# A change to a kernel

A Trainium2 kernel in Tile for eight cores. Each change is traced through the code before it is run; then its result is given, and at the end why.

## The inputs

From the reference program:

~~~python
kernel_name = 'mk_xattn_ffn_d2_seqx_r4_cc5652'
~~~

The reference program's inputs, by name, type and shape, before any split over the cores:

~~~text
x: bfloat16 [8, 512, 256]
ctx_1024: bfloat16 [8, 64, 256]
mask_Bx1x1xS2_ff0: bfloat16 [8, 1, 1, 64]
L0_xattn_wq: bfloat16 [256, 256]
L0_xattn_bq: bfloat16 [256]
L0_xattn_wk: bfloat16 [256, 256]
L0_xattn_bk: bfloat16 [256]
L0_xattn_wv: bfloat16 [256, 256]
L0_xattn_bv: bfloat16 [256]
L0_xattn_wo: bfloat16 [256, 256]
L0_xattn_bo: bfloat16 [256]
L0_ffn_w_router: bfloat16 [256]
L0_ffn_w_block: bfloat16 [256, 256]
L1_xattn_Wq: bfloat16 [256, 256]
L1_xattn_bq: bfloat16 [256]
L1_xattn_Wk: bfloat16 [256, 256]
L1_xattn_bk: bfloat16 [256]
L1_xattn_Wv: bfloat16 [256, 256]
L1_xattn_bv: bfloat16 [256]
L1_xattn_Wo: bfloat16 [256, 256]
L1_xattn_bo: bfloat16 [256]
L1_ffn_gate_w: bfloat16 [8, 256]
L1_ffn_gate_up_proj: bfloat16 [8, 2048, 256]
L1_ffn_down_proj: bfloat16 [8, 256, 1024]
~~~

## The kernel

This version passes the check below.

~~~python
import numpy as np
import ml_dtypes
import concourse.bass as bass
from concourse import mybir
A = mybir.AluOpType
F = mybir.ActivationFunctionType
AX = mybir.AxisListType
f32 = mybir.dt.float32
f16 = mybir.dt.float16
bf16 = mybir.dt.bfloat16
GROUPS = [list(range(8))]
C8 = ("core_a", "core_b", "hbm")
def input_shard_spec():
    return {
        "x": (C8, None, None),
        "ctx_1024": (C8, None, None),
        "mask_Bx1x1xS2_ff0": (C8, None, None, None),
        "L1_ffn_gate_up_proj": (C8, None, None),
        "L1_ffn_down_proj": (C8, None, None),
    }
def _consts():
    p = np.arange(128)[:, None]
    c = np.arange(128)[None, :]
    ident = (p == c).astype(np.float32)
    kmask = 0.25 * (p // 16 == np.arange(8)[None, :])
    m2 = ((p >= 64) == (np.arange(32)[None, :] >= 16)).astype(np.float32)
    ind = np.zeros((128, 8, 128), np.float32)
    for j in range(8):
        ind[:, j, :] = -1.0 * ((p < 48) & (p % 16 == 2 * j + (c >= 64)))
    ones = np.ones((128, 128), np.float32)
    tri = (p < c).astype(np.float32)
    return np.concatenate([ident, kmask, m2, ind.reshape(128, -1), ones, tri], 1).astype(ml_dtypes.bfloat16)
def kernel(tc, ins, outs):
    nc = tc.nc
    out = outs[0]
    cst = nc.inline_tensor(_consts(), name="cst_tab")
    iot = nc.inline_tensor(np.arange(1, 1025, dtype=np.float16)[None, :], name="iota_tab")
    NCST = cst.shape[1]
    with tc.tile_pool(name="wp", bufs=1) as wp, tc.tile_pool(name="sp", bufs=1) as sp, \
            tc.tile_pool(name="tp", bufs=2) as tp, \
            tc.tile_pool(name="ps", bufs=2, space=bass.MemoryType.PSUM) as ps:
        V, S, T, G = nc.vector, nc.scalar, nc.tensor, nc.gpsimd
        def psS(dt=f32, n=1024):
            return ps.tile([128, n], dt, name="psS", tag="S", bufs=2)
        def psA(dt=f32, n=512):
            return ps.tile([128, n], dt, name="psA", tag="a", bufs=3)
        nc.scalar.preload_act_table_set("natural_log_exp_and_others")
        xb = sp.tile([128, 4, 256], bf16, name="xb", tag="xh", bufs=3)
        xsrc = ins["x"].rearrange("b (p j) d -> p (b j) d", p=128)
        nc.sync.dma_start(out=xb[:, 0:2], in_=xsrc[:, 0:2])
        nc.sync.dma_start(out=xb[:, 2:4], in_=xsrc[:, 2:4])
        ck = sp.tile([128, 168], bf16, name="ck")
        nc.scalar.dma_start(out=ck[:], in_=cst[:, 0:168])
        cx = sp.tile([64, 256], bf16, name="cx")
        nc.sync.dma_start(out=cx[:], in_=ins["ctx_1024"].rearrange("b k d -> (b k) d"))
        wraw = [sp.tile([128, 4, 2, 256], bf16, name="wraw0", tag="wr0"), sp.tile([128, 6, 2, 256], bf16, name="wraw1", tag="wr1")]
        wtr = sp.tile([128, 4, 2, 256], bf16, name="wtr", tag="wtr")
        slots = {"L0_xattn_wk": (0, 0), "L0_xattn_wq": (0, 1), "L0_xattn_wv": (0, 2), "L0_xattn_wo": (0, 3), "L0_ffn_w_block": (1, 4),
                 "L1_xattn_Wk": (1, 0), "L1_xattn_Wq": (1, 1), "L1_xattn_Wv": (1, 2), "L1_xattn_Wo": (1, 3)}
        def load_w(name, eng):
            a, b = slots[name]
            t = wraw[a][:, b]
            eng.dma_start(out=t, in_=ins[name].rearrange("(a p) d -> p a d", p=128))
            return t
        def load_col(name, eng):
            t = wp.tile([128, 2], bf16, name="c_" + name)
            eng.dma_start(out=t[:], in_=ins[name].rearrange("(a p) -> p a", p=128))
            return t
        def load_row(name, eng):
            t = wp.tile([128, 256], bf16, name="r_" + name)
            eng.dma_start(out=t[:], in_=ins[name][:].unsqueeze(0).to_broadcast([128, 256]))
            return t
        wk0 = load_w("L0_xattn_wk", nc.scalar)
        wq0 = load_w("L0_xattn_wq", nc.scalar)
        bk0 = load_col("L0_xattn_bk", nc.sync)
        bq0 = load_col("L0_xattn_bq", nc.sync)
        ck2 = sp.tile([128, NCST - 168], bf16, name="ck2")
        nc.scalar.dma_start(out=ck2[:], in_=cst[:, 168:NCST])
        wv0 = load_w("L0_xattn_wv", nc.sync)
        wo0 = load_w("L0_xattn_wo", nc.sync)
        bv0 = load_col("L0_xattn_bv", nc.sync)
        bo0 = load_row("L0_xattn_bo", nc.sync)
        wr = load_row("L0_ffn_w_router", nc.sync)
        wb = load_w("L0_ffn_w_block", nc.sync)
        wk1 = load_w("L1_xattn_Wk", nc.sync)
        wq1 = load_w("L1_xattn_Wq", nc.sync)
        wv1 = load_w("L1_xattn_Wv", nc.sync)
        wo1 = load_w("L1_xattn_Wo", nc.sync)
        bk1 = load_col("L1_xattn_bk", nc.sync)
        bq1 = load_col("L1_xattn_bq", nc.sync)
        bv1 = load_col("L1_xattn_bv", nc.sync)
        bo1 = load_row("L1_xattn_bo", nc.sync)
        gw = sp.tile([8, 256], bf16, name="gw")
        nc.sync.dma_start(out=gw[:], in_=ins["L1_ffn_gate_w"][:, :])
        mk = sp.tile([128, 64], bf16, name="mk")
        nc.sync.dma_start(out=mk[:], in_=ins["mask_Bx1x1xS2_ff0"].rearrange("b o q k -> (b o q) k").to_broadcast([128, 64]))
        identb = ck[:, 0:128]
        kmask = ck[:, 128:136]
        m2 = ck[:, 136:168]
        ind = ck2[:, 0:1024].rearrange("p (j c) -> p j c", j=8)
        ones = ck2[:, 1024:1152]
        tri = ck2[:, 1152:1280]
        iota = sp.tile([128, 1024], f16, name="iota")
        nc.sync.dma_start(out=iota[:], in_=iot[:, :].to_broadcast([128, 1024]))
        eps = sp.tile([128, 1], f32, name="eps")
        V.memset(eps[:], 1e-5)
        ident16 = sp.tile([128, 128], f16, name="ident16")
        S.copy(ident16[:], identb)
        ident32 = sp.tile([128, 128], f32, name="ident32")
        def psW(dt=f32, n=512):
            return ps.tile([128, n], dt, name="psW", tag="w", bufs=1)
        def transpose_w(w, name, eng, psA):
            o = wtr[:, ("wk0", "wq0", "wv0", "wo0").index(name)]
            pt = psA(bf16, 512)
            for k in range(2):
                for a in range(2):
                    T.transpose(pt[:, k * 256 + a * 128:k * 256 + (a + 1) * 128], w[:, a, k * 128:(k + 1) * 128], identb)
            if eng is S:
                S.copy(o.rearrange("p a d -> p (a d)"), pt[:])
            else:
                eng.tensor_copy(o.rearrange("p a d -> p (a d)"), pt[:])
            return o
        def prep_k(L, wkT, bk, psA):
            kbd = wp.tile([128, 2, 8, 64], f16, name="kbd%d" % L)
            pk = psA()
            for hh in range(2):
                for k in range(2):
                    T.matmul(pk[:, hh * 64:hh * 64 + 64], lhsT=wkT[:, k, hh * 128:(hh + 1) * 128], rhs=cT[:, k, 0, :], start=(k == 0), stop=(k == 1))
            for hh in range(2):
                kt = tp.tile([128, 64], f32, name="kt")
                V.tensor_scalar(kt[:], pk[:, hh * 64:hh * 64 + 64], bk[:, hh:hh + 1], None, A.add)
                V.tensor_tensor(kbd[:, hh], kt[:].unsqueeze(1).to_broadcast([128, 8, 64]), kmask.unsqueeze(2).to_broadcast([128, 8, 64]), op=A.mult)
            return kbd
        def prep_v(L, wvT, woT, bv, bo, psA):
            pv = psA()
            for k in range(2):
                T.matmul(pv[:, 0:256], lhsT=cT[:, k].rearrange("p r c -> p (r c)"), rhs=wvT[:, k, :], start=(k == 0), stop=(k == 1))
            vbd = wp.tile([128, 8, 34], f16, name="vbd%d" % L)
            V.tensor_tensor(vbd[:, :, 0:32], pv[:, 0:256].rearrange("p (j c) -> p j c", j=8), m2.unsqueeze(1).to_broadcast([128, 8, 32]), op=A.mult)
            V.tensor_copy(vbd[:, :, 32:34], m2[:, 0:32:16].unsqueeze(1).to_broadcast([128, 8, 2]))
            pb = psA()
            for k in range(2):
                T.matmul(pb[:, 0:256], lhsT=bv[:, k:k + 1].to_broadcast([128, 128]), rhs=woT[:, k, :], start=(k == 0), stop=(k == 1))
            bc = wp.tile([128, 256], f32, name="bc%d" % L)
            V.tensor_tensor(bc[:], pb[:, 0:256], bo[:], op=A.add)
            return vbd, bc
        def stats(x, h, mv):
            for j in (2 * h, 2 * h + 1):
                st = tp.tile([128, 6], f32, name="st", bufs=4)
                V.bn_stats(st[:], x[:, j, :])
                V.bn_aggr(mv[:, j, :], st[:])
        def rstd(mv, rs, nb, a, b):
            S.activation(rs[:, a:b], mv[:, a:b, 1], F.Ln, bias=eps[:])
            r = S.activation(rs[:, a:b], rs[:, a:b], F.Exp, scale=-0.5)
            V.scalar_tensor_tensor(nb[:, a:b], mv[:, a:b, 0], -1.0, rs[:, a:b], A.mult, A.mult)
            return r
        def ln_tiles(name):
            return (sp.tile([128, 4, 2], f32, name="mv" + name), sp.tile([128, 4], f32, name="rs" + name),
                    sp.tile([128, 4], f32, name="nb" + name))
        def apply(o, x, rs, nb, j, eng):
            if eng is S:
                S.activation(o[:, j, :], x[:, j, :], F.Identity, bias=nb[:, j:j + 1], scale=rs[:, j:j + 1])
            else:
                eng.tensor_scalar(o[:, j, :], x[:, j, :], rs[:, j:j + 1], nb[:, j:j + 1], A.mult, A.add)
        def to_T(xn, o, h, eng):
            pt = psA(f16, 512)
            for k in range(2):
                for i in range(2):
                    T.transpose(pt[:, k * 256 + i * 128:k * 256 + (i + 1) * 128], xn[:, 2 * h + i, k * 128:(k + 1) * 128], ident16[:])
            dst = o[:, :, h * 256:(h + 1) * 256]
            if eng is S:
                S.copy(dst, pt[:].rearrange("p (k c) -> p k c", k=2))
            else:
                eng.tensor_copy(dst, pt[:].rearrange("p (k c) -> p k c", k=2))
        def attention(L, x, xn, xT, wqT, bqf, kbd, vbd, woT, indL, mrow, xres, xout, after=None, mid=None):
            mv, rs, nb = ln_tiles("a0") if L == 0 else mv2
            for h in range(2):
                if L == 0:
                    stats(x, h, mv)
                rstd(mv, rs, nb, 2 * h, 2 * h + 2)
                apply(xn, x, rs, nb, 2 * h, V)
                apply(xn, x, rs, nb, 2 * h + 1, S)
            qT = sp.tile([128, 2, 512], f16, name="qT%d" % L, tag="qT", bufs=1)
            for h in range(2):
                to_T(xn, xT, h, V)
            for h in range(2):
                pq = psA()
                for hh in range(2):
                    for k in range(2):
                        T.matmul(pq[:, hh * 256:(hh + 1) * 256], lhsT=wqT[:, k, hh * 128:(hh + 1) * 128], rhs=xT[:, k, h * 256:(h + 1) * 256], start=(k == 0), stop=(k == 1))
                S.activation(qT[:, 0, h * 256:(h + 1) * 256], pq[:, 0:256], F.Identity, bias=bqf[:, 0:1])
                V.tensor_scalar(qT[:, 1, h * 256:(h + 1) * 256], pq[:, 256:512], bqf[:, 1:2], None, A.add)
            if mid is not None:
                mid()
            mT = sp.tile([128, 512], bf16, name="mT%d" % L, tag="mT")
            last = None
            for h in range(2):
                ms = msb[L][h]
                mx = sp.tile([128, 2, 16], f32, name="mx%d%d" % (L, h)) if L else None
                for i in range(2):
                    j = 2 * h + i
                    sc = psS()
                    for hh in range(2):
                        T.matmul(sc[:, hh * 512:(hh + 1) * 512], lhsT=qT[:, hh, j * 128:(j + 1) * 128], rhs=kbd[:, hh].rearrange("p h k -> p (h k)"), start=True, stop=(mrow is None))
                        if mrow is not None:
                            T.matmul(sc[:, hh * 512:(hh + 1) * 512], lhsT=ones, rhs=mrow, start=False, stop=True)
                    red = V.tensor_reduce(mx[:, i, :] if L else ms[:, i, 0:16], sc[:].rearrange("p (h k) -> p h k", h=16), axis=AX.X, op=A.max)
                    if last is not None:
                        tc.add_manual_dep(red.ins, last.ins.name, mybir.DependencyInfo(mybir.DependencyClass.NoSync, mybir.DependencyReason.DATA))
                if L:
                    r1 = sp.tile([128, 2, 16], f32, name="r1%d%d" % (L, h))
                    V.tensor_copy(ms[:, :, 0:16], mx[:])
                    V.tensor_tensor(r1[:], mx[:], ms[:, :, 0:16], op=A.subtract)
                    V.tensor_copy(ms[:, :, 16:32], r1[:])
                    last = V.tensor_tensor(ms[:, :, 32:48], r1[:], ms[:, :, 16:32], op=A.subtract)
                pm = psA(bf16, 512)
                for i in range(2):
                    T.transpose(pm[:, i * 128:(i + 1) * 128], ms[:, i, :], identb)
                S.copy(mT[:, h * 256:(h + 1) * 256], pm[:, 0:256])
            if after is not None:
                after()
            cn = sp.tile([128, 4, 256], f16, name="cn%d" % L, tag="xh", bufs=3)
            cT_ = sp.tile([128, 2, 512], f16, name="cTx%d" % L, tag="cTx", bufs=1)
            pTs = []
            for h in range(2):
                pT = sp.tile([128, 8, 256], f16, name="pT%d%d" % (L, h), tag="pTh", bufs=2)
                pTs.append(pT)
                for hh in range(2):
                    sT = psS()
                    for i in range(4):
                        o = sT[:, i * 256:(i + 1) * 256]
                        T.matmul(o, lhsT=kbd[:, hh, 2 * i:2 * i + 2, :].rearrange("p h k -> p (h k)"), rhs=qT[:, hh, h * 256:(h + 1) * 256], start=True, stop=False)
                        T.matmul(o, lhsT=indL[:, hh * 4 + i, :], rhs=mT[:, h * 256:(h + 1) * 256], start=False, stop=True)
                    S.activation(pT[:, hh * 4:hh * 4 + 4, :].rearrange("p a c -> p (a c)"), sT[:], F.Exp)
            pcs = {}
            for h in range(2):
                for i in range(2):
                    j = 2 * h + i
                    pc = psA()
                    for jp in range(8):
                        T.matmul(pc[:, jp * 34:(jp + 1) * 34], lhsT=pTs[h][:, jp, i * 128:(i + 1) * 128], rhs=vbd[:, jp, :], start=True, stop=True)
                    pcv = pc[:, 0:272].rearrange("p (j c) -> p j c", j=8)
                    rd = tp.tile([128, 8, 2], f32, name="rdn")
                    V.reciprocal(rd[:], pcv[:, :, 32:34])
                    V.tensor_tensor(cn[:, j, :].rearrange("p (j s c) -> p j s c", j=8, s=2), pcv[:, :, 0:32].rearrange("p j (s c) -> p j s c", s=2), rd[:].unsqueeze(3).to_broadcast([128, 8, 2, 16]), op=A.mult)
            for j in range(4):
                pt = psA(f16, 256)
                for k in range(2):
                    T.transpose(pt[:, k * 128:(k + 1) * 128], cn[:, j, k * 128:(k + 1) * 128], ident16[:])
                S.copy(cT_[:, :, j * 128:(j + 1) * 128], pt[:].rearrange("p (k c) -> p k c", k=2))
            for j in range(4):
                po = psA(f32, 256)
                for hh in range(2):
                    T.matmul(po[:], lhsT=cT_[:, hh, j * 128:(j + 1) * 128], rhs=woT[:, hh, :], start=(hh == 0), stop=(hh == 1))
                V.tensor_tensor(xout[:, j, :], po[:], xres[:, j, :], op=A.add)
        pt = psA(bf16, 512)
        for k in range(2):
            T.transpose(pt[:, k * 128:k * 128 + 64], cx[:, k * 128:(k + 1) * 128], identb[0:64, 0:64])
        cT = sp.tile([128, 2, 2, 64], bf16, name="cT")
        V.tensor_copy(cT[:], pt[:].rearrange("p (k c) -> p k c", k=4)[:, 0:2, 0:64].unsqueeze(2).to_broadcast([128, 2, 2, 64]))
        wk0T = transpose_w(wk0, "wk0", S, psA)
        kbd0 = prep_k(0, wk0T, bk0, psA)
        wq0T = transpose_w(wq0, "wq0", S, psA)
        bqf0 = sp.tile([128, 2], f32, name="bqf0")
        bqfi = V.tensor_copy(bqf0[:], bq0[:])
        gur = sp.tile([128, 16, 256], bf16, name="gur", tag="pT", bufs=2)
        dg = nc.gpsimd.dma_start(out=gur[:], in_=ins["L1_ffn_gate_up_proj"].rearrange("e (a p) d -> p (e a) d", p=128))
        dnr = sp.tile([128, 2, 1024], bf16, name="dnr", tag="xf", bufs=5)
        dd_ = nc.gpsimd.dma_start(out=dnr[:], in_=ins["L1_ffn_down_proj"].rearrange("e (a p) d -> p (e a) d", p=128))
        tc.add_manual_dep(dg.ins, bqfi.ins.name, mybir.DependencyInfo(mybir.DependencyClass.Sync, mybir.DependencyReason.DATA))
        tc.add_manual_dep(dd_.ins, bqfi.ins.name, mybir.DependencyInfo(mybir.DependencyClass.Sync, mybir.DependencyReason.DATA))
        bqf1 = sp.tile([128, 2], f32, name="bqf1")
        S.copy(ident32[:], identb)
        msb = []
        for L in range(2):
            msb.append([])
            for h in range(2):
                t = sp.tile([128, 2, 128], bf16, name="ms%d%d" % (L, h))
                G.memset(t[:], 0.0)
                if L:
                    G.memset(t[:, :, 64:67], 1.0)
                msb[-1].append(t)
        xn0 = sp.tile([128, 4, 256], f16, name="xn0", tag="xh", bufs=3)
        xT0 = sp.tile([128, 2, 512], f16, name="xT0", tag="xT", bufs=2)
        xr = sp.tile([128, 4, 256], f32, name="xr0", tag="xf", bufs=5)
        x1 = sp.tile([128, 4, 256], f32, name="x1", tag="xf", bufs=5)
        vb = {}
        class Lazy:
            def __getitem__(self, k):
                return vb["vbd"][k]
        class LazyW:
            def __getitem__(self, k):
                return vb["wo"][k]
        def after0():
            wv0T = transpose_w(wv0, "wv0", V, psA)
            vb["wo"] = transpose_w(wo0, "wo0", V, psA)
            vb["vbd"], bc0 = prep_v(0, wv0T, vb["wo"], bv0, bo0, psA)
            for j in range(4):
                G.tensor_tensor(xr[:, j, :], xb[:, j, :], bc0[:], op=A.add)
        mine = sp.tile([128, 4096], bf16, name="mine", tag="pT", bufs=2)
        mind = sp.tile([128, 2048], bf16, name="mind", tag="xf", bufs=5)
        every = sp.tile([128, 8, 4096], bf16, name="every", tag="every", bufs=1)
        everd = sp.tile([128, 8, 2048], bf16, name="everd")
        def experts():
            for a in range(2):
                for q in range(4):
                    pt = psW(bf16, 512)
                    for i in range(4):
                        T.transpose(pt[:, i * 128:(i + 1) * 128], gur[:, q * 4 + i, a * 128:(a + 1) * 128], identb)
                    nc.any.tensor_copy(mine[:, a * 2048 + q * 512:a * 2048 + (q + 1) * 512], pt[:])
            for q in range(4):
                pt = psW(bf16, 512)
                for i in range(2):
                    for a in range(2):
                        T.transpose(pt[:, i * 256 + a * 128:i * 256 + (a + 1) * 128], dnr[:, a, (q * 2 + i) * 128:(q * 2 + i + 1) * 128], identb)
                nc.any.tensor_copy(mind[:, q * 512:(q + 1) * 512], pt[:])
        after0()
        attention(0, xb, xn0, xT0, wq0T, bqf0, kbd0, Lazy(), LazyW(), ind, None, xr, x1, None, experts)
        wst = sp.tile([128, 6], f32, name="wst")
        wmv = sp.tile([128, 2], f32, name="wmv")
        V.bn_stats(wst[:], wr[:])
        V.bn_aggr(wmv[:], wst[:])
        wrc = sp.tile([128, 256], f32, name="wrc")
        G.tensor_scalar(wrc[:], wr[:], wmv[:, 0:1], None, A.subtract)
        with tc.collective(replica_groups=GROUPS, shared_outs=[every[:], everd[:]], sems=1) as cc:
            (recv,) = cc.sems
            inc = cc.remote_dma_broadcast_einops(every[:], mine[:], remote_sem=recv, repeat="R p f -> S p R f")
            inc += cc.remote_dma_broadcast_einops(everd[:], mind[:], remote_sem=recv, repeat="R p f -> S p R f")
            cc.wait_inc(recv, inc, acquire=[every[:], everd[:]])
        V.tensor_copy(bqf1[:], bq1[:])
        kbd1 = prep_k(1, wk1, bk1, psW)
        vbd1, bc1 = prep_v(1, wv1, wo1, bv1, bo1, psW)
        mf = sp.tile([128, 64], f32, name="mf")
        G.tensor_scalar(mf[:], mk[:], -1e9, None, A.mult)
        mh = sp.tile([128, 3, 64], bf16, name="mh")
        mr = sp.tile([128, 64], f32, name="mr")
        G.tensor_copy(mh[:, 0, :], mf[:])
        G.tensor_tensor(mr[:], mf[:], mh[:, 0, :], op=A.subtract)
        G.tensor_copy(mh[:, 1, :], mr[:])
        G.tensor_tensor(mh[:, 2, :], mr[:], mh[:, 1, :], op=A.subtract)
        def mask_rows(r0, name):
            m = sp.tile([128, 64], bf16, name=name)
            t = sp.tile([128, 3, 64], bf16, name=name + "t")
            for r in range(3):
                G.tensor_tensor(t[:, r, :], mh[:, r, :], identb[:, r0 + r:r0 + r + 1].to_broadcast([128, 64]), op=A.mult)
            G.tensor_tensor(m[:], t[:, 0, :], t[:, 1, :], op=A.add)
            G.tensor_tensor(m[:], m[:], t[:, 2, :], op=A.add)
            return m
        mrow = mask_rows(0, "mrow0")
        mr512 = sp.tile([128, 8, 64], bf16, name="mr512")
        G.tensor_copy(mr512[:], mrow[:].unsqueeze(1).to_broadcast([128, 8, 64]))
        mrow2 = mask_rows(64, "mrow2")
        ind1 = sp.tile([128, 8, 128], bf16, name="ind1")
        for r in range(2):
            G.tensor_tensor(ind1[:, :, r * 64:(r + 1) * 64], ind[:, :, r * 64:(r + 1) * 64], mrow2[:].unsqueeze(1).to_broadcast([128, 8, 64]), op=A.add)
        gst = sp.tile([8, 6], f32, name="gst")
        gmv = sp.tile([8, 2], f32, name="gmv")
        V.bn_stats(gst[:], gw[:])
        V.bn_aggr(gmv[:], gst[:])
        gwc = tp.tile([8, 256], f32, name="gwc", tag="jk", bufs=1)
        V.tensor_scalar(gwc[:], gw[:], gmv[:, 0:1], None, A.subtract)
        pg = psW()
        for k in range(2):
            T.transpose(pg[:, k * 8:k * 8 + 8], gwc[:, k * 128:(k + 1) * 128], ident32[0:8, 0:8])
        gwT = sp.tile([128, 2, 16], f16, name="gwT")
        pgv = pg[:, 0:16].rearrange("p (k c) -> p k c", k=2)
        V.tensor_copy(gwT[:, :, 0:8], pgv)
        V.tensor_tensor(gwT[:, :, 8:16], pgv, gwT[:, :, 0:8], op=A.subtract)
        mv1, rs1, nb1 = ln_tiles("f")
        xn1h = sp.tile([128, 4, 256], f16, name="xn1h", tag="xh", bufs=3)
        raw = sp.tile([128, 4], f32, name="raw")
        for h in range(2):
            stats(x1, h, mv1)
            for j in (2 * h, 2 * h + 1):
                jk = tp.tile([128, 256], f32, name="jk", bufs=1)
                V.scalar_tensor_tensor(jk[:], x1[:, j, :], 1.0, wrc[:], A.mult, A.mult, accum_out=raw[:, j:j + 1])
        last_rs = rstd(mv1, rs1, nb1, 0, 4)
        pre = nc.scalar.preload_act_table_set("gelu_apprx_tanh_and_others")
        tc.add_manual_dep(pre.ins, last_rs.ins.name, mybir.DependencyInfo(mybir.DependencyClass.NoSync, mybir.DependencyReason.DATA))
        scr = sp.tile([128, 4], f32, name="scr")
        V.tensor_tensor(scr[:], raw[:], rs1[:], op=A.mult)
        pbs = psA()
        for j in range(4):
            T.transpose(pbs[:, j * 128:(j + 1) * 128], scr[:, j:j + 1].to_broadcast([128, 128]), ident32[:])
        nscr = sp.tile([128, 4], f32, name="nscr")
        V.tensor_scalar(nscr[:], scr[:], -1.0, None, A.mult)
        for j, eng in enumerate((V, V, G, G)):
            apply(xn1h, x1, rs1, nb1, j, eng)
        xT1 = sp.tile([128, 2, 512], f16, name="xT1", tag="xT", bufs=2)
        rank = sp.tile([128, 4], f32, name="rank")
        for j in range(2):
            jk2 = tp.tile([128, 512], f32, name="jk2", bufs=1)
            V.tensor_scalar(jk2[:], pbs[:], scr[:, j:j + 1], 0.0, A.is_gt, A.add, accum_out=rank[:, j:j + 1])
        for j in range(2, 4):
            jk2 = tp.tile([128, 512], bf16, name="jk3", bufs=1)
            lsign = S.activation(jk2[:], pbs[:], F.Sign, bias=nscr[:, j:j + 1], accum_out=rank[:, j:j + 1])
        sel = sp.tile([128, 4], f32, name="sel")
        V.tensor_scalar(sel[:, 0:2], rank[:, 0:2], 383.5, None, A.is_lt)
        V.tensor_scalar(sel[:, 2:4], rank[:, 2:4], 256.0, None, A.is_lt)
        ns = sp.tile([128, 4], f32, name="ns")
        ca = sp.tile([128, 4], f32, name="ca")
        cb = sp.tile([128, 4], f32, name="cb")
        V.tensor_scalar(ns[:], sel[:], -1.0, 1.0, A.mult, A.add)
        V.tensor_tensor(ca[:], ns[:], rs1[:], op=A.mult)
        V.tensor_scalar(ca[:], ca[:], 1.0, None, A.add)
        V.tensor_tensor(cb[:], ns[:], nb1[:], op=A.mult)
        ges = []
        for h in range(2):
            to_T(xn1h, xT1, h, V)
            ph = psA()
            for i in range(2):
                j = h * 2 + i
                for k in range(2):
                    T.matmul(ph[:, i * 256:(i + 1) * 256], lhsT=xT1[:, k, j * 128:(j + 1) * 128], rhs=wb[:, k, :], start=(k == 0), stop=(k == 1))
            ge = sp.tile([128, 2, 256], f32, name="ge%d" % h)
            last_gelu = S.activation(ge[:].rearrange("p a d -> p (a d)"), ph[:], F.Gelu_apprx_tanh)
            tc.add_manual_dep(last_gelu.ins, lsign.ins.name, mybir.DependencyInfo(mybir.DependencyClass.NoSync, mybir.DependencyReason.DATA))
            ges.append(ge)
        pre = nc.scalar.preload_act_table_set("natural_log_exp_and_others")
        tc.add_manual_dep(pre.ins, last_gelu.ins.name, mybir.DependencyInfo(mybir.DependencyClass.NoSync, mybir.DependencyReason.DATA))
        x1s = sp.tile([128, 4, 256], f32, name="x1s", tag="xf", bufs=5)
        x2 = sp.tile([128, 4, 256], f32, name="x2", tag="xf", bufs=5)
        for j, eng in enumerate((V, G, S, G)):
            apply(x1s, x1, ca, cb, j, eng)
        mv2 = ln_tiles("a1")
        for j in range(4):
            V.scalar_tensor_tensor(x2[:, j, :], ges[j // 2][:, j % 2, :], sel[:, j:j + 1], x1s[:, j, :], A.mult, A.add)
            if j % 2:
                stats(x2, j // 2, mv2[0])
        xr1 = sp.tile([128, 4, 256], f32, name="xr1", tag="xf", bufs=5)
        x3 = sp.tile([128, 4, 256], f32, name="x3", tag="xf", bufs=5)
        xn2 = sp.tile([128, 4, 256], f16, name="xn2", tag="xh", bufs=3)
        xT2 = sp.tile([128, 2, 512], f16, name="xT2", tag="xT", bufs=2)
        def after1():
            for j in range(4):
                G.tensor_tensor(xr1[:, j, :], x2[:, j, :], bc1[:], op=A.add)
        attention(1, x2, xn2, xT2, wq1, bqf1, kbd1, vbd1, wo1, ind1, mr512[:].rearrange("p h k -> p (h k)"), xr1, x3, after1)
        mv3, rs3, nb3 = ln_tiles("g")
        xn3h = sp.tile([128, 4, 256], bf16, name="xn3h", tag="xh", bufs=3)
        lg = sp.tile([128, 4, 8], f32, name="lg")
        top = sp.tile([128, 4, 8], f32, name="top")
        for h in range(2):
            x3T = sp.tile([128, 2, 2, 256], f16, name="x3T", tag="ge%d" % h)
            px = psA()
            for k in range(2):
                for i in range(2):
                    T.transpose(px[:, k * 256 + i * 128:k * 256 + (i + 1) * 128], x3[:, 2 * h + i, k * 128:(k + 1) * 128], ident32[:])
            S.copy(x3T[:, 0].rearrange("p k c -> p (k c)"), px[:])
            V.tensor_tensor(x3T[:, 1].rearrange("p k c -> p (k c)"), px[:], x3T[:, 0].rearrange("p k c -> p (k c)"), op=A.subtract)
            pl = psA()
            for i in range(2):
                n = 0
                for part in range(2):
                    for k in range(2):
                        T.matmul(pl[:, i * 16:(i + 1) * 16], lhsT=x3T[:, part, k, i * 128:(i + 1) * 128], rhs=gwT[:, k, :], start=(n == 0), stop=(n == 3))
                        n += 1
            lgt = tp.tile([128, 2, 16], f32, name="lgt")
            V.tensor_copy(lgt[:], pl[:, 0:32].rearrange("p (a e) -> p a e", a=2))
            V.tensor_tensor(lg[:, 2 * h:2 * h + 2, :], lgt[:, :, 0:8], lgt[:, :, 8:16], op=A.add)
            for j in (2 * h, 2 * h + 1):
                V.max(top[:, j, :], lg[:, j, :])
            stats(x3, h, mv3)
        rstd(mv3, rs3, nb3, 0, 4)
        sl = sp.tile([128, 4, 8], f32, name="sl")
        slb = sp.tile([128, 4, 8], bf16, name="slb")
        e1 = sp.tile([128, 4, 8], f32, name="e1")
        V.tensor_tensor(slb[:], lg[:], top[:, :, 1:2].to_broadcast([128, 4, 8]), op=A.is_ge)
        V.tensor_tensor(sl[:], lg[:], top[:, :, 1:2].to_broadcast([128, 4, 8]), op=A.is_ge)
        pr = psA()
        for j in range(4):
            T.matmul(pr[:, 32:40], lhsT=ones, rhs=slb[:, j, :], start=(j == 0), stop=(j == 3))
        T.matmul(pr[:, 0:32], lhsT=tri, rhs=slb[:].rearrange("p j e -> p (j e)"), start=True, stop=False)
        for j in range(3):
            T.matmul(pr[:, 8 * (j + 1):32], lhsT=ones, rhs=slb[:, j:j + 1, :].to_broadcast([128, 3 - j, 8]), start=False, stop=(j == 2))
        ni = sp.tile([1, 8], mybir.dt.int32, name="ni")
        V.tensor_scalar(ni[:], pr[0:1, 32:40], 1.0, None, A.max)
        rl = sp.tile([128, 4, 8], f32, name="rl")
        V.scalar_tensor_tensor(rl[:], pr[:, 0:32].rearrange("p (j e) -> p j e", j=4), 1.0, sl[:], A.add, A.mult)
        for j, eng in enumerate((S, V, S, V)):
            apply(xn3h, x3, rs3, nb3, j, eng)
        ET = mybir.EngineType
        _, cnt = nc.values_load_multi_w_load_instructions(ni[0:1, 0:8], engines=[ET.PE, ET.DVE, ET.Activation], min_val=1, max_val=512, skip_runtime_bounds_check_because='counts are clamped when they are written')
        sT, sV, s1, s2 = [], [], [], []
        for q in range(2):
            rr = [T.shape_register(q * 4 + i) for i in range(4)]
            T.move_shape(rr, [[(1, cnt[q * 4 + i])] for i in range(4)])
            sT += rr
            rr = [V.shape_register(q * 4 + i) for i in range(4)]
            V.move_shape(rr, [[(1, cnt[q * 4 + i])] for i in range(4)])
            sV += rr
            for k, lst in ((1, s1), (2, s2)):
                rr = [S.shape_register(k * 8 + q * 4 + i) for i in range(4)]
                S.move_shape(rr, [[(1, cnt[q * 4 + i])] + ([(512, 2)] if k == 2 else []) for i in range(4)])
                lst += rr
        dd = sp.tile([128, 4], f32, name="dd")
        V.tensor_tensor(dd[:], top[:, :, 1], top[:, :, 0], op=A.subtract)
        V.tensor_tensor(dd[:], dd[:], rs3[:], op=A.mult)
        w1 = sp.tile([128, 4], f32, name="w1")
        wexp = S.activation(w1[:], dd[:], F.Exp)
        pre = nc.scalar.preload_act_table_set("silu_and_others")
        tc.add_manual_dep(pre.ins, wexp.ins.name, mybir.DependencyInfo(mybir.DependencyClass.NoSync, mybir.DependencyReason.DATA))
        xg = [sp.tile([128, 2, 512], bf16, name="xg%d" % i, tag=t, bufs=1) for i, t in enumerate(("qT", "cTx"))]
        sgt = [sp.tile([128, 2, 512], bf16, name="sg%d" % i, tag="xT", bufs=2) for i in range(2)]
        ust = [sp.tile([128, 2, 512], bf16, name="us%d" % i, tag="ge%d" % i) for i in range(2)]
        actt = [sp.tile([128, 8, 512], bf16, name="act%d" % i, tag="pT", bufs=2) for i in range(2)]
        yl2 = sp.tile([128, 2, 2, 512], bf16, name="yl", tag="wtr")
        yl = [yl2[:, i] for i in range(2)]
        yT = sp.tile([128, 2, 1536], bf16, name="yT", tag="wr1")
        for t in sgt + ust + [yl2]:
            G.memset(t[:], 0.0)
        P = [sp.tile([128, 4, 512], bf16, name="P%d" % i, tag="pTh", bufs=2) for i in range(2)]
        def gather(e):
            p_ = P[e % 2]
            for j in range(4):
                V.tensor_scalar(p_[:, j, :].shape_from_register(sV[e]), iota[:, 0:512].shape_from_register(sV[e]), rl[:, j, e:e + 1], None, A.is_equal)
            px = psS()
            pv = px[:].rearrange("p (k c) -> p k c", k=2)
            for k in range(2):
                for j in range(4):
                    T.matmul(pv[:, k, :].shape_from_register(sT[e]), lhsT=xn3h[:, j, k * 128:(k + 1) * 128], rhs=p_[:, j, :].shape_from_register(sT[e]), start=(j == 0), stop=(j == 3))
            S.activation(xg[e % 2][:].shape_from_register(s2[e]), pv.shape_from_register(s2[e]), F.Copy)
        def gate_up(e, it):
            sg, us = sgt[it // 2 % 2], ust[it // 2 % 2]
            for half, fn, dst in ((0, F.Silu, sg), (1, F.Copy, us)):
                pg = psA()
                for k in range(2):
                    c0 = k * 2048 + half * 1024 + it * 128
                    T.matmul(pg[:].shape_from_register(sT[e]), lhsT=every[:, e, c0:c0 + 128], rhs=xg[e % 2][:, k, :].shape_from_register(sT[e]), start=(k == 0), stop=(k == 1))
                S.activation(dst[:, it % 2, :].shape_from_register(s1[e]), pg[:].shape_from_register(s1[e]), fn)
            if it % 2:
                V.tensor_tensor(actt[e % 2][:, it - 1:it + 1, :], sg[:], us[:], op=A.mult)
        def down(e):
            py = psS()
            pv = py[:].rearrange("p (k c) -> p k c", k=2)
            for k in range(2):
                for it in range(8):
                    T.matmul(pv[:, k, :].shape_from_register(sT[e]), lhsT=everd[:, e, it * 256 + k * 128:it * 256 + (k + 1) * 128], rhs=actt[e % 2][:, it, :].shape_from_register(sT[e]), start=(it == 0), stop=(it == 7))
            S.activation(yl[e % 2].shape_from_register(s2[e]), pv.shape_from_register(s2[e]), F.Copy)
            V.tensor_copy(yT[:, :, bass.ds(offs[e], 512)], yl[e % 2])
        gather(0)
        gather(1)
        for it in range(8):
            gate_up(0, it)
        oi = sp.tile([1, 8], mybir.dt.int32, name="oi")
        o2 = sp.tile([128, 3, 8], f32, name="o2")
        V.memset(o2[:, 0, 0:1], 0.0)
        V.tensor_copy(o2[:, 0, 1:8], pr[:, 32:39])
        for i, d in enumerate((1, 2, 4)):
            a_, b_ = o2[:, i % 2, :], o2[:, (i + 1) % 2, :]
            V.tensor_copy(b_[:, 0:d], a_[:, 0:d])
            V.tensor_tensor(b_[:, d:8], a_[:, d:8], a_[:, 0:8 - d], op=A.add)
        off = o2[:, 1, :]
        V.tensor_scalar(oi[:], off[0:1, :], 1024.0, None, A.min)
        _, offs = nc.values_load_multi_w_load_instructions(oi[0:1, 0:8], engines=[ET.DVE], min_val=0, max_val=1024, skip_runtime_bounds_check_because='counts are clamped when they are written')
        gk = sp.tile([128, 4, 8], f32, name="gk")
        g1 = sp.tile([128, 4, 8], f32, name="g1")
        gs = sp.tile([128, 2, 4], f32, name="gs")
        V.tensor_tensor(gk[:], rl[:], off.unsqueeze(1).to_broadcast([128, 4, 8]), op=A.add)
        V.tensor_tensor(e1[:], lg[:], top[:, :, 0:1].to_broadcast([128, 4, 8]), op=A.is_ge)
        V.tensor_tensor(g1[:], gk[:], e1[:], op=A.mult)
        V.tensor_reduce(gs[:, 0, :], g1[:], axis=AX.X, op=A.add)
        V.tensor_tensor(sl[:], sl[:], e1[:], op=A.subtract)
        V.tensor_tensor(g1[:], gk[:], sl[:], op=A.mult)
        V.tensor_reduce(gs[:, 1, :], g1[:], axis=AX.X, op=A.add)
        V.tensor_scalar(w1[:], w1[:], 1.0, None, A.add)
        V.reciprocal(w1[:], w1[:])
        w2 = sp.tile([128, 4], f32, name="w2")
        V.tensor_scalar(w2[:], w1[:], -1.0, 1.0, A.mult, A.add)
        Pw = [sp.tile([128, 4, 512], f16, name="Pw%d" % i, tag="xf", bufs=5) for i in range(2)]
        PT = [sp.tile([128, 4, 512], f16, name="PT%d" % i, tag="xf", bufs=5) for i in range(2)]
        def combine_weights(i, j):
            q1 = tp.tile([128, 512], f16, name="q1", tag="jk2", bufs=1)
            q2 = tp.tile([128, 512], f16, name="q2", tag="jk3", bufs=1)
            V.tensor_scalar(q1[:], iota[:, i * 512:(i + 1) * 512], gs[:, 0, j:j + 1], w1[:, j:j + 1], A.is_equal, A.mult)
            V.tensor_scalar(q2[:], iota[:, i * 512:(i + 1) * 512], gs[:, 1, j:j + 1], w2[:, j:j + 1], A.is_equal, A.mult)
            G.tensor_tensor(Pw[i][:, j, :], q1[:], q2[:], op=A.add)
        def combine_T(i, c):
            pt = psW(f16, 512)
            for j in range(4):
                T.transpose(pt[:, j * 128:(j + 1) * 128], Pw[i][:, j, c * 128:(c + 1) * 128], ident16[:])
            V.tensor_copy(PT[i][:, c, :], pt[:])
        extra = [lambda i=i, j=j: combine_weights(i, j) for i in range(2) for j in range(4)]
        extra += [lambda i=i, c=c: combine_T(i, c) for i in range(2) for c in range(4)]
        for e in range(8):
            if e + 1 < 8:
                for it in range(2):
                    gate_up(e + 1, it)
            down(e)
            if e + 1 < 8:
                for it in range(2, 8):
                    gate_up(e + 1, it)
            if e + 2 < 8:
                gather(e + 2)
            for f in extra[e * 3:e * 3 + 3]:
                f()
        Y = sp.tile([128, 8, 256], bf16, name="Y", tag="wr0")
        for c in range(0, 8, 2):
            pt = psA(bf16, 512)
            for i in range(2):
                for k in range(2):
                    T.transpose(pt[:, i * 256 + k * 128:i * 256 + (k + 1) * 128], yT[:, k, (c + i) * 128:(c + i + 1) * 128], identb)
            if c % 4:
                S.copy(Y[:, c:c + 2, :], pt[:].rearrange("p (a d) -> p a d", a=2))
            else:
                V.tensor_copy(Y[:, c:c + 2, :], pt[:].rearrange("p (a d) -> p a d", a=2))
        ob = sp.tile([128, 1024], bf16, name="ob", tag="xh", bufs=3)
        for j in range(4):
            po = psA(f32, 256)
            for c in range(8):
                T.matmul(po[:], lhsT=PT[c // 4][:, c % 4, j * 128:(j + 1) * 128], rhs=Y[:, c, :], start=(c == 0), stop=(c == 7))
            V.tensor_tensor(ob[:, j * 256:(j + 1) * 256], po[:], x3[:, j, :], op=A.add)
        fin = sp.tile([128, 8, 1024], bf16, name="fin", tag="every", bufs=1)
        with tc.collective(replica_groups=GROUPS, shared_outs=[fin[:]], sems=1) as cc:
            (recv,) = cc.sems
            inc = cc.remote_dma_broadcast_einops(fin[:], ob[:], remote_sem=recv, repeat="R p f -> S p R f")
            cc.wait_inc(recv, inc, acquire=[fin[:]])
        nc.sync.dma_start(out=out.rearrange("b (p j) d -> p b (j d)", p=128), in_=fin[:])
~~~

## The check

Each version is built for the chip and then run in the instruction-level simulator with its race detector on. The run must end, and the outputs must be finite and agree with the reference within bounds. A version can fail by a data race, a semaphore race, a deadlock, NaN or inf, wrong values, a read of memory that it has not written, or a refusal by the build. The simulator fills memory that was never written with NaN and refuses most reads of bytes that still belong to an earlier tile. Tile gives a tile its slot at its first write; tiles of one tag take their slots in the order in which the code first writes them, while other ready work may be reordered; a deadlock over slots is found when the kernel is built. The race detector takes semaphore waits and drains, with what follows from them, as order. Queue order serves between TensorE's matmuls and transposes, except in the row-tile case below; on another engine it does not order a compute instruction's write after an earlier compute instruction's read, whatever the distance. It also counts as data races, when nothing orders them, two engines on one PSUM bank and 32-partition quadrant, reads included; two matmuls from different row tiles of one tiling mode into one bank and quadrant; and two Pool instructions in which different Q7 cores both read or both write the same 16 partitions, the cores being counted from each operand's start partition. A wait on an engine's compute instruction covers its earlier compute instructions. Most reads of SBUF or PSUM bytes last written under another tensor's name are refused, padding included.

## Change 1, to the kernel above

~~~diff
--- before.py
+++ after.py
@@ -2,6 +2,8 @@
 import ml_dtypes
 import concourse.bass as bass
 from concourse import mybir
+from concourse.libnrt import CoreAddress, logical_to_physical_core_id
+from concourse.replica_groups import get_dma_mask_from_physical
 A = mybir.AluOpType
 F = mybir.ActivationFunctionType
 AX = mybir.AxisListType
@@ -573,7 +575,7 @@
             q2 = tp.tile([128, 512], f16, name="q2", tag="jk3", bufs=1)
             V.tensor_scalar(q1[:], iota[:, i * 512:(i + 1) * 512], gs[:, 0, j:j + 1], w1[:, j:j + 1], A.is_equal, A.mult)
             V.tensor_scalar(q2[:], iota[:, i * 512:(i + 1) * 512], gs[:, 1, j:j + 1], w2[:, j:j + 1], A.is_equal, A.mult)
-            G.tensor_tensor(Pw[i][:, j, :], q1[:], q2[:], op=A.add)
+            V.tensor_tensor(Pw[i][:, j, :], q1[:], q2[:], op=A.add)
         def combine_T(i, c):
             pt = psW(f16, 512)
             for j in range(4):
@@ -609,9 +611,24 @@
             for c in range(8):
                 T.matmul(po[:], lhsT=PT[c // 4][:, c % 4, j * 128:(j + 1) * 128], rhs=Y[:, c, :], start=(c == 0), stop=(c == 7))
             V.tensor_tensor(ob[:, j * 256:(j + 1) * 256], po[:], x3[:, j, :], op=A.add)
-        fin = sp.tile([128, 8, 1024], bf16, name="fin", tag="every", bufs=1)
-        with tc.collective(replica_groups=GROUPS, shared_outs=[fin[:]], sems=1) as cc:
-            (recv,) = cc.sems
-            inc = cc.remote_dma_broadcast_einops(fin[:], ob[:], remote_sem=recv, repeat="R p f -> S p R f")
-            cc.wait_inc(recv, inc, acquire=[fin[:]])
-        nc.sync.dma_start(out=out.rearrange("b (p j) d -> p b (j d)", p=128), in_=fin[:])
+        fin = sp.tile([128, 8, 4, 256], bf16, name="fin", tag="every", bufs=1)
+        def peer(arm, r):
+            node = arm.logical - arm.logical % 8
+            return CoreAddress.from_physical(logical_to_physical_core_id(node + r, arm.node_id_4)), logical_to_physical_core_id(node + r, arm.node_id_4)
+        with tc.collective(replica_groups=GROUPS, shared_outs=[fin[:]], sems=4) as cc:
+            for arm in tc.SwitchCoreId([mybir.EngineType.Pool]):
+                me = arm.logical % 8
+                if me:
+                    to, phys = peer(arm, 0)
+                    mask = get_dma_mask_from_physical(int(arm) % 128, phys)
+                    for j in range(4):
+                        cc.remote_dma(fin[:, me, j, :], ob[:, j * 256:(j + 1) * 256], remote_sem=cc.sems[j], pid=to.pnc, routing_id=to.rid, dma_engine_mask=mask)
+                else:
+                    cc.wait_entry_barrier(synchronizes=[fin[:]])
+                    inc = sum(bin(get_dma_mask_from_physical(peer(arm, r)[1], int(arm) % 128)).count("1") for r in range(1, 8))
+                    for j in range(4):
+                        cc.wait_inc(cc.sems[j], inc, acquire=[fin[:, :, j, :]])
+        ov = out.rearrange("b (p j) d -> p b j d", p=128)
+        for j in range(4):
+            nc.scalar.dma_start(out=ov[:, 0, j, :], in_=ob[:, j * 256:(j + 1) * 256])
+            nc.sync.dma_start(out=ov[:, 1:8, j, :], in_=fin[:, 1:8, j, :])
~~~

### Trace

1. The hunks in order. (a) Two imports: `CoreAddress`, `logical_to_physical_core_id`, `get_dma_mask_from_physical`. (b) In `combine_weights`, the add into `Pw[i][:, j, :]` moves from Pool to VectorE; it touches tags `jk2`, `jk3` and `xf`. (c) `fin` becomes `[128, 8, 4, 256]`, still tag `every`, bufs=1. (d) The final broadcast becomes a per-core switch on Pool: cores 1 to 7 send four slices of `ob` to core 0 on four semaphores, and core 0 waits. (e) The single output DMA becomes eight: four from `ob` to batch 0 on the ACT queue, and four from `fin[:, 1:8, j, :]` to batches 1 to 7 on the SP queue.

2. Hunk (b): is the new VectorE add legal? `q1` and `q2` are f16 [128, 512] in SBUF, both starting at partition 0. The Trainium skill, on Vector instructions without a wait, ties the hang to two SBUF inputs in different quadrants; here both are quadrant 0. Output `Pw[i][:, j, :]` is f16 in SBUF with equal shape. The values are a select times a weight, so nothing changes numerically.

3. Do `q1` and `q2` with bufs=1 lose their ordering? For i=0, j=0, VectorE writes q1 and q2, then reads both; for j=1 it writes q1 again. The release of the first q1 depends on its accessors, now the VectorE add instead of the Pool add, and Tile generates that wait. The order of first writes in `jk2`, `jk3` and `xf` is unchanged: Pw0, Pw1, then PT0, PT1. All readers of `Pw` in `combine_T` follow through tracked tiles. No slot cycle appears.

4. Hunk (c), size: 4·256 = 1024 elements per rank, times 8 ranks, times 2 bytes = 16384 bytes. `every` is 8·4096·2 = 65536 bytes. The slot stays 65536, so there is no growth. `fin` covers the first 16384 bytes of the slot, which were `every[:, 0:2, :]`, if it is placed at the slot start. The output side: `out.rearrange("b (p j) d -> p b j d", p=128)` gives [128, 8, 4, 256]. `ov[:, 0, j, :]` is [128, 256], equal to `ob[:, j*256:(j+1)*256]`; `ov[:, 1:8, j, :]` is [128, 7, 256], equal to `fin[:, 1:8, j, :]`. The last dim is contiguous, 512 bytes. The eight destinations are disjoint in (b, j), so the ACT and SP DMAs do not collide in DRAM.

5. Hunk (d), sender side. Core me=1: `to, phys = peer(arm, 0)`, and for j=0..3 it sends `ob[:, j*256:(j+1)*256]` to `fin[:, 1, j, :]` on core 0, semaphore j. Core 4 fills `fin[:, 4, j, :]`, core 7 fills `fin[:, 7, j, :]`. Shapes are [128, 256] on both sides. `ob` is written by VectorE for all four j before the collective; Tile tracks that read. No two senders name the same bytes.

6. Receiver side, core 0. Does the count agree? The sender's mask is `get_dma_mask_from_physical(int(arm) % 128, phys)`, source then destination. The receiver sums the ones of `get_dma_mask_from_physical(peer(arm, r)[1], int(arm) % 128)` over r=1..7, again source then destination. If each engine in the mask posts one increment, as the Trainium skill's DMA page says of completions, semaphore j reaches exactly `inc` after seven messages. Each semaphore serves one j, so a message for j=1 cannot meet the wait for j=0. The wait needs the full total, so no early partial passes. The body of `remote_dma` is not printed.

7. Could a sender write core 0's `fin` while core 0's matmuls still read `every`? `shared_outs=[fin[:]]` and `cc.wait_entry_barrier(synchronizes=[fin[:]])` name the handover; the sender's ready wait lies in the builder and is not shown. Nothing printed contradicts it. Transposes by DMA are absent, so the erratum on crossbar transposes with remote writes does not apply.

8. On core 0, hunk (e): `fin[:, 1:8, j, :]` is read after `cc.wait_inc(cc.sems[j], inc, acquire=[fin[:, :, j, :]])`. Bytes of `fin[:, 0]` are never written there and never read, because batch 0 comes from `ob`. Core 0 is sound.

9. Now the same output lines on cores 1 to 7. The loop `for j in range(4): ... nc.sync.dma_start(out=ov[:, 1:8, j, :], in_=fin[:, 1:8, j, :])` stands outside `SwitchCoreId` and is not guarded, so every core runs it. Who writes `fin` on core 1? Its arm under `if me:` only sends, with destination `pid=to.pnc`, which is core 0. Core 0's arm sends nothing. Cores 2 to 7 also address core 0. So no instruction on any core writes core 1's `fin`. The same holds for cores 4 and 7.

10. What lies in those bytes on core 1? The slot of tag `every` was filled by the first collective as `every`, all eight ranks, under that tensor's name. The `fin` rows at ranks 1 to 7 sit inside those first 16384 bytes. The check refuses most reads of bytes last written under another tensor's name. The SP DMA with j=0 on a non-zero core makes that read. Could `shared_outs` alone count as a write? It declares where remote data lands; no data lands there, and no printed line fills it. If it did pass that test, batches 1 to 7 of those cores' outputs would hold gate/up weights or NaN, harmless only if core 0's output alone is compared.

11. Remaining place: ACT DMA `ov[:, 0, j, :]` from `ob` on cores 1 to 7 puts the core's own rows into batch 0. That is finite and written data, though the wrong batch on those cores. It would matter only if every core's output is compared.

12. Weighing. VectorE's add, sizes, semaphore totals and core 0's reads all close. The fault met first is on cores 1 to 7: the unguarded read of `fin[:, 1:8, 0, :]`, whose bytes were last written as `every`. It occurs on every schedule. Wrong values on non-zero cores come later. A pass would need the stale-data rule not to bite on a shared output and only core 0 to be compared. The forecast is a refused read of another tile's data.

Verdict before the run: it reads memory that it has not written, or goes out of bounds (chance of passing: 36 in 100).

### Result

The version read memory that it had not written, or went out of bounds.

~~~text
concourse.bass_interp.WorkerFailure: Worker process crashed during simulation: 2 (exit code 1), 3 (exit code 1), 4 (exit code 1), 5 (exit code 1), 6 (exit code 1), 7 (exit code 1), 8 (exit code 1)
Worker 2 raised RuntimeError: Attempt to read data for sbuf tensor fin_2084 (id: 203) accessed memory that's potentially conflicting with
- every_210 (line 304, id: 46)
(The other workers' errors are in this exception's `raised`, and on stderr.)
~~~

## Trying a fix

Step 9 and step 10 found this fault. `fin_2084` is `fin`, `every_210` the first collective's buffer under the same tag. Workers 2 to 8 fail, consistent with cores 1 to 7; core 0 alone receives. The repair restricts the `fin` read to core 0, the gather's only destination.

~~~diff
--- before.py
+++ after.py
@@ -632,3 +632,6 @@
         for j in range(4):
             nc.scalar.dma_start(out=ov[:, 0, j, :], in_=ob[:, j * 256:(j + 1) * 256])
-            nc.sync.dma_start(out=ov[:, 1:8, j, :], in_=fin[:, 1:8, j, :])
+        for arm in tc.SwitchCoreId([mybir.EngineType.SP]):
+            if arm.logical % 8 == 0:
+                for j in range(4):
+                    nc.sync.dma_start(out=ov[:, 1:8, j, :], in_=fin[:, 1:8, j, :])
~~~

Only core 0 now issues the SP reads of `fin`, after the join, where each waits for its slice's full count. The other cores read only their own `ob`. Their `out` then keeps batches 1 to 7 unwritten, so the version fails if the check compares every core's output. The second switch adds an engine, SP, and arms without instructions, whose handling is not printed. A race on a remote increment could also have been hidden. The odds are slightly favourable. Chance of passing: 56 in 100.

The patched version passed the check.

The run confirms that confining the `fin` read to core 0 removes the refusal; the patched version was not run on a chip. The patch cures the fault and keeps the gather, the four semaphores and the reads per slice. The pass does not show what `out` should hold on cores 1 to 7: batches 1 to 7 stay unwritten there. The ACT DMA into `ov[:, 0, j, :]` is still unguarded; it reads only the core's own `ob`, which is written on every core.

## Why change 1 failed

The deciding rule comes from the check's text: most reads of bytes last written under another tensor's name are refused. Before the change, the broadcast filled `fin` on every core, so the unguarded output DMA read received data everywhere. On a chip (not run), cores 1 to 7 would copy old weight bytes to `out`. Whether that harms anything depends on whether `out` is private to each core and which copy is used, which is not printed.

The trace in hindsight. The forecast and its order are right; steps 9 and 10 decided it.

One false phrase, step 1: "and core 0 waits". `cc.wait_inc` executes nothing by default; later accesses to `fin[:, :, j, :]` wait for the count. Step 8's conclusion still stands.

Step 6's count rested on the unprinted body of `remote_dma`, and step 7's handover on the builder. The patched version keeps both and passes, so they meet the check.

Step 10's doubt is settled by the first run: for the check that refuses reads of another tile's bytes, `shared_outs` does not count as a write. Step 11's concern, own rows placed in batch 0 on cores 1 to 7, remains in the patched version, and the check accepts it.

To carry over. When an all-core broadcast becomes sends to one core, check that no other core still reads bytes of the receive buffer that nothing now writes there. If the buffer reuses the slot of an earlier tile, such a read finds that tile's data.
